# A change to a kernel

A Trainium2 kernel in raw Bass. Each change is traced through the code before it is run; then its result is given, and at the end why.

## The inputs

The reference program's inputs, by name, type and shape:

~~~text
x: float32 [4, 512, 512]
ctx_512: float32 [4, 512, 128]
g_xattn: float32 [2]
g_ffn: float32 [2]
L0_xattn_Wq: float32 [128, 128]
L0_xattn_Wk: float32 [128, 128]
L0_xattn_gamma_raw: float32 []
L0_ffn_router_w: float32 [512, 8]
L0_ffn_w_gate: float32 [8, 512, 256]
L0_ffn_w_up: float32 [8, 512, 256]
L0_ffn_w_down: float32 [8, 256, 512]
L0_ffn_sw_gate: float32 [512, 512]
L0_ffn_sw_up: float32 [512, 512]
L0_ffn_sw_down: float32 [512, 512]
L1_xattn_W_k: float32 [128, 128]
L1_xattn_b_k: float32 [128]
L1_xattn_ln_gamma: float32 [512]
L1_xattn_ln_beta: float32 [512]
L1_ffn_ln1_w: float32 [512]
L1_ffn_ln2_w: float32 [512]
L1_ffn_Wq: float32 [512, 512]
L1_ffn_Wk: float32 [512, 512]
L1_ffn_Wv: float32 [512, 512]
L1_ffn_Wo: float32 [512, 512]
L1_ffn_A: float32 [512, 16]
L1_ffn_B: float32 [16, 2048]
L1_ffn_W_in_base: float32 [2048, 512]
L1_ffn_W_up_base: float32 [2048, 512]
L1_ffn_W_down: float32 [512, 2048]
~~~

## The kernel

This version passes the check below. Parts that the changes do not touch are left out, as marked.

~~~python
from contextlib import ExitStack
import concourse.bass as bass
from concourse import mybir
P = 128
F32 = mybir.dt.float32
F32R = mybir.dt.float32r
BF16 = mybir.dt.bfloat16
U32 = mybir.dt.uint32
I32 = mybir.dt.int32
ALU = mybir.AluOpType
ACT = mybir.ActivationFunctionType
AX = mybir.AxisListType.X
B, N, D = 4, 512, 512
C = 128
T = B * N // P
R = N // P
DC = D // P
# ... lines 18 to 24 left out
VT = 7
ST = T - VT
GROUPS = (slice(0, (ST + 1) // 2), slice((ST + 1) // 2, ST))
E_ = 8
UH = 256
HC = UH // P
MOE_UNITS = E_ + 2
KV_EPS = 1e-6
KV_SCALE = N ** -0.5
HEADS = 16
HD = D // HEADS
RK = 16
F_ = 2048
MLP_UNITS = F_ // UH
ATT_SCALE = 1.0 / HD ** 0.5
# ... lines 40 to 47 left out
        self.sem, self.value = sem, 0
def linked(eng, count):
    def step(ins):
        count.value += 1
        ins.then_inc(count.sem, 1)
        eng.wait_ge(count.sem, count.value)
    return step
def chained(eng, sem, start):
    count = [start]
    def step(ins):
        count[0] += 1
        ins.then_inc(sem, 1)
        eng.wait_ge(sem, count[0])
    return step
# ... lines 62 to 67 left out
        def sem(name):
            return ctx.enter_context(nc.semaphore(name))
        bank = ctx.enter_context(nc.psum_tensor("bank", [P, 8, 512], F32))
        x = sb("x", [P, T, D])
        ident = sb("ident", [P, P])
# ... lines 73 to 104 left out
    x, bank, ident, gates, tg, gam = g["x"], g["bank"], g["ident"], g["gates"], g["tg"], g["gam"]
    stats, mv, half, rstd, nmr, sm1 = g["stats"], g["mv"], g["half"], g["rstd"], g["nmr"], g["sm1"]
    with ExitStack() as scope:
        def s_(name, shape, dt=F32):
            return sb(name, shape, dt, scope)
        S = s_("sim", [P, T, N])
# ... lines 111 to 126 left out
        sel = s_("selc", [P, T])
# ... lines 128 to 145 left out
        cst = sem("gr_constants")
# ... lines 147 to 329 left out
    x, bank, ident, tg, stats, mv = g["x"], g["bank"], g["ident"], g["tg"], g["stats"], g["mv"]
    half, rstd, nmr, sm1 = g["half"], g["rstd"], g["nmr"], g["sm1"]
    with ExitStack() as scope:
        def s_(name, shape, dt=F32):
            return sb(name, shape, dt, scope)
        xT_hi = s_("moe_xT_hi", [P, DC, B * N], F32R)
        xT_lo = s_("moe_xT_lo", [P, DC, B * N], F32R)
# ... lines 337 to 472 left out
def gated_units(nc, s_, sem, tag, x, bank, xT_hi, xT_lo, units, source, coefs=None, gate=None, mod=None):
# ... lines 474 to 503 left out
    with nc.Block() as block:
# ... lines 505 to 608 left out
        def _(dve):
# ... lines 610 to 612 left out
            def hidden(n, tb):
# ... lines 614 to 618 left out
                for c in range(HC):
                    dve.wait_ge(hhi_r, 2 * n + c + 1)
                    dve.tensor_tensor(h_lo[:, tb % 2, c, :], hid[:, c, :], h_hi[:, tb % 2, c, :].bitcast(F32),
                                      ALU.subtract).then_inc(hlo_r, 1)
# ... lines 623 to 641 left out
def phase_kv(nc, sb, sem, g):
    x, bank, ident, tg, stats, mv = g["x"], g["bank"], g["ident"], g["tg"], g["stats"], g["mv"]
    half, rstd, nmr, sm1 = g["half"], g["rstd"], g["nmr"], g["sm1"]
    with ExitStack() as scope:
        def s_(name, shape, dt=F32):
            return sb(name, shape, dt, scope)
# ... lines 648 to 654 left out
        xn = s_("kv_xn", [P, R, D])
# ... lines 656 to 679 left out
        ot_r = sem("kv_outT_ready")
# ... lines 681 to 686 left out
        mx_r = sem("kv_max_ready")
        ex_r = sem("kv_exp_ready")
        x_r = sem("kv_x_ready")
        with nc.Block() as block:
            @block.sync
            def _(sp):
                sp.dma_start(ctxT[:], g["ctxT_in"].rearrange("c (b n) -> c b n", b=B)).then_inc(w_in, 16)
                sp.dma_start(wk[:], g["WkT"]).then_inc(w_in, 16)
                sp.dma_start(bk[:], g["b_k"].unsqueeze(1)).then_inc(w_in, 16)
# ... lines 696 to 698 left out
            def _(pe):
                pe.wait_ge(w_in, 80)
                for b in range(B):
# ... lines 702 to 721 left out
                    if b >= 1:
                        pe.wait_ge(ot_r, b)
# ... lines 724 to 726 left out
                    pe.wait_ge(ot_r, b + 1)
# ... lines 728 to 733 left out
            def _(act):
                act.wait_ge(ln_r, 1)
                act.wait_ge(w_in, 80)
                def prepare(b):
# ... lines 738 to 746 left out
                    for r in range(R):
                        t = R * b + r
                        act.activation(xn[:, r, :], x[:, t, :], ACT.Identity, bias=nmr[:, t:t + 1],
                                       scale=rstd[:, t:t + 1]).then_inc(xn_r, 1)
                    for c in range(DC):
# ... lines 752 to 754 left out
                        act.activation(xnT[:, c, :], bank[:, (c + 2) % 4, :], ACT.Copy).then_inc(xt_r, 1)
                    act.wait_ge(ot_p, b + 1)
                    act.activation(outT[:, b % 2, :], bank[:, 2, :], ACT.Copy).then_inc(ot_r, 1)
                def soften(b):
# ... lines 759 to 761 left out
                    for r in range(R):
                        act.activation(y[:, r, :], bank[:, 4 + r, :], ACT.Identity, bias=sn[:, r:r + 1],
                                       scale=sr[:, r:r + 1]).then_inc(y_r, 1)
                    act.wait_ge(mx_r, b + 1)
                    if b >= 1:
                        act.wait_ge(x_r, R * b)
                    for r in range(R):
                        act.activation(ex[:, r, :], yb[:, r, :], ACT.Exp, bias=nmax[:, r:r + 1],
                                       accum_out=total[:, r:r + 1]).then_inc(ex_r, 1)
# ... lines 771 to 774 left out
            def _(pool):
# ... lines 776 to 780 left out
                for b in range(B):
# ... lines 782 to 785 left out
                    step(pool.tensor_scalar(sv[:], smv[:, :, 1], KV_SCALE * KV_SCALE, KV_EPS, ALU.mult, ALU.add))
# ... lines 787 to 790 left out
                    for r in range(R):
                        pool.wait_ge(yg_r, R * b + r + 1)
                        if b >= 1 and r == 0:
                            pool.wait_ge(ex_r, R * b)
                        pool.tensor_tensor(yb[:, r, :], y[:, r, :], beta[:], ALU.add).then_inc(yb_r, 1)
            @block.vector
            def _(dve):
# ... lines 798 to 805 left out
                for b in range(B):
# ... lines 807 to 817 left out
                    for r in range(R):
                        dve.wait_ge(yb_r, R * b + r + 1)
                        if b >= 1 and r == 0:
                            dve.wait_ge(ex_r, R * b)
                        last = dve.reduce_max(nmax[:, r:r + 1], yb[:, r, :], AX)
                    step(last)
                    dve.tensor_scalar(nmax[:], nmax[:], -1.0, None, ALU.mult).then_inc(mx_r, 1)
                    dve.wait_ge(ex_r, R * b + R)
                    if b >= 1:
                        dve.wait_ge(x_r, R * b)
                    step(dve.reciprocal(share[:], total[:]))
                    step(dve.tensor_scalar(share[:], share[:], tg[:, 1:2], None, ALU.mult))
                    for r in range(R):
                        t = R * b + r
                        dve.scalar_tensor_tensor(x[:, t, :], ex[:, r, :], share[:, r:r + 1], x[:, t, :],
                                                 ALU.mult, ALU.add).then_inc(x_r, 1)
def phase_attention_mlp(nc, sb, sem, g):
    x, bank, ident, tg, stats, mv = g["x"], g["bank"], g["ident"], g["tg"], g["stats"], g["mv"]
    half, rstd, nmr, sm1 = g["half"], g["rstd"], g["nmr"], g["sm1"]
    with ExitStack() as scope:
        def s_(name, shape, dt=F32):
            return sb(name, shape, dt, scope)
        n_sc = s_("n_scale", [P, T])
        n_bi = s_("n_bias", [P, T])
        mod = s_("mod", [P, T, RK])
# ... lines 843 to 847 left out
def phase_attention(nc, s_, sem, g):
    x, bank, ident, tg, stats, mv = g["x"], g["bank"], g["ident"], g["tg"], g["stats"], g["mv"]
    half, rstd, nmr, sm1 = g["half"], g["rstd"], g["nmr"], g["sm1"]
    n_sc, n_bi, r_sc, r_bi, mod = g["n_sc"], g["n_bi"], g["r_sc"], g["r_bi"], g["mod"]
    GH = P // HD
    GB = HEADS // GH
    US = GH * R
    KQ = 3 * HD
    raw = s_("at_raw", [P, 2, DC, D])
    wq_hi = s_("at_wq_hi", [P, DC, D], F32R)
    wq_lo = s_("at_wq_lo", [P, DC, D], F32R)
    wk_hi = s_("at_wk_hi", [P, DC, D], F32R)
    wk_lo = s_("at_wk_lo", [P, DC, D], F32R)
    wu_hi = s_("at_wu_hi", [P, DC, HEADS * RK], F32R)
    wu_lo = s_("at_wu_lo", [P, DC, HEADS * RK], F32R)
    A = s_("at_A", [P, DC, RK])
    woa = s_("at_woa", [P, DC, GH, RK])
    ln1 = s_("at_ln1", [P, DC])
    xn = s_("at_n", [P, R, D])
    xT_hi = s_("at_xT_hi", [P, DC, N], F32R)
    xT_lo = s_("at_xT_lo", [P, DC, N], F32R)
    q_hi = s_("at_q_hi", [P, N], F32R)
    q_lo = s_("at_q_lo", [P, N], F32R)
    k_hi = s_("at_k_hi", [P, N], F32R)
# ... lines 872 to 879 stand in the diff
    ident_r = s_("at_ident", [P, P], F32R)
# ... lines 881 to 889 stand in the diff
    woa_p, woa_r = sem("at_woa_done"), sem("at_woa_ready")
    wu_p, wu_h, wu_l = sem("at_wu_done"), sem("at_wu_hi_ready"), sem("at_wu_lo_ready")
    wqk_h, wqk_l = sem("at_wqk_hi_ready"), sem("at_wqk_lo_ready")
    cst = sem("at_constants_ready")
    n_r = sem("at_n_ready")
    xt_p, xt_h, xt_l = sem("at_xT_transposed"), sem("at_xT_hi_ready"), sem("at_xT_lo_ready")
    q_p, q_h, q_l = sem("at_q_done"), sem("at_q_hi_ready"), sem("at_q_lo_ready")
    k_p, k_h, k_l = sem("at_k_done"), sem("at_k_hi_ready"), sem("at_k_lo_ready")
    u_p, u_r = sem("at_U_done"), sem("at_U_ready")
    qk_in = [sem(f"at_qk_of_head{j}_placed") for j in range(GH)]
    s_p, mx_r = sem("at_scores_done"), sem("at_max_ready")
# ... lines 901 to 909 stand in the diff
    def each_step(step):
        step(-2, 2, True, False, False)
        step(-1, 3, True, True, False)
        return lambda b, last: [step(GB * b + oc, oc, not (last and oc >= 2), not (last and oc == 3), True)
                                for oc in range(GB)]
    def run(eng, step):
        batch = each_step(step)
# ... lines 917 to 932 stand in the diff
            sp.dma_start(raw[:, 1], g["Wv"].rearrange("(c p) d -> p c d", p=P)).then_inc(v_in, 16)
# ... lines 934 to 945 stand in the diff
                    at_least(sp, q_l, G + 3)
                    at_least(sp, k_l, G + 3)
                if probs:
                    at_least(sp, st_p, US * G + R * (j + 1) + ST_LEAD)
                hp = slice(j * HD, (j + 1) * HD)
                for k, (pq, pk) in enumerate(((q_hi, k_hi), (q_lo, k_hi), (q_hi, k_lo))):
                    rows = slice(k * HD, (k + 1) * HD)
# ... lines 953 to 975 stand in the diff
                step(pool.affine_select(out=mask_f[:], in_=mask_f[:], compare_op=ALU.is_ge, fill=MASKED, base=0,
                                        pattern=[[-sign, P]], channel_multiplier=sign))
                step(pool.tensor_copy(dst[:], mask_f[:]))
            pool.tensor_copy(ident_r[:], ident[:]).then_inc(cst, 1)
# ... lines 980 to 983 left out
            step(pool.tensor_scalar(sm1[:], sm1[:], 1.0, KV_EPS, ALU.mult, ALU.add))
            step(pool.tensor_tensor(sm1[:], sm1[:], half[:], ALU.pow))
            step(pool.tensor_tensor(n_sc[:], rstd[:], sm1[:], ALU.mult))
            step(pool.tensor_tensor(n_bi[:], nmr[:], sm1[:], ALU.mult))
            step(pool.tensor_scalar(r_sc[:], rstd[:], tg[:, 3:4], 1.0, ALU.mult, ALU.add))
            pool.tensor_scalar(r_bi[:], nmr[:], tg[:, 3:4], 0.0, ALU.mult, ALU.add).then_inc(ln_r, 1)
# ... lines 990 to 999 stand in the diff
                    last = pe.matmul(bank[:, 2, m * RK:(m + 1) * RK], raw[:, 0, c, m * P:(m + 1) * P], A[:, c, :],
                                     start=c == 0, stop=c == DC - 1)
            last.then_inc(woa_p, 1)
            pe.wait_ge(v_in, 16)
            pe.wait_ge(woa_r, 1)
            for d in range(DC):
                for m in range(DC):
                    last = pe.matmul(bank[:, 3 + d, m * GH * RK:(m + 1) * GH * RK], raw[:, 1, m, d * P:(d + 1) * P],
                                     woa[:, m], start=True, stop=True)
                last.then_inc(wu_p, 1)
# ... lines 1010 to 1053 stand in the diff
                if qt == 0:
                    at_least(pe, qk_in[h], 96 * (G + 2))
                at_least(pe, mx_r, US * (G + 1) + s - 1)
# ... lines 1057 to 1113 stand in the diff
            act.sem_inc(ex_r, EX_LEAD)
            for d in range(DC):
                act.wait_ge(wu_p, d + 1)
                act.activation(wu_hi[:, d, :], bank[:, 3 + d, 0:HEADS * RK], ACT.Copy).then_inc(wu_h, 1)
            act.wait_ge(q_in, 32)
            act.activation(wq_hi[:], raw[:, 0], ACT.Copy)
            act.activation(wk_hi[:], raw[:, 1], ACT.Copy).then_inc(wqk_h, 1)
            act.wait_ge(w_in, 48)
            def normalise(b):
                at_least(act, xt_p, DC * b)
                act.wait_ge(ln_r, 1)
                for r in range(R):
                    act.activation(xn[:, r, :], x[:, bass.ds(R * b + r, 1), :].rearrange("p o d -> p (o d)"),
                                   ACT.Identity, bias=n_bi[:, bass.ds(R * b + r, 1)],
                                   scale=n_sc[:, bass.ds(R * b + r, 1)]).then_inc(n_r, 1)
# ... lines 1129 to 1181 stand in the diff
            with act.Fori(0, B - 1) as b:
                turn[0] = b
                batch(b, False)
            batch(B - 1, True)
# ... lines 1186 to 1191 stand in the diff
            step_(last)
            for t in range(T):
                last = dve.bn_aggr(mv[:, t, :], stats[:, t, :])
            last.then_inc(st_r, 1)
            dve.wait_ge(woa_p, 1)
            dve.wait_ge(cst, 1)
            for j in range(GH):
                rows = slice(j * HD, (j + 1) * HD)
                last = dve.tensor_copy(woa[rows, :, j, :], bank[rows, 2, 0:DC * RK].rearrange("p (m r) -> p m r", r=RK))
            last.then_inc(woa_r, 1)
            for d in range(DC):
                dve.wait_ge(wu_h, d + 1)
                dve.tensor_tensor(wu_lo[:, d, :], bank[:, 3 + d, 0:HEADS * RK], wu_hi[:, d, :].bitcast(F32),
                                  ALU.subtract).then_inc(wu_l, 1)
# ... lines 1206 to 1221 stand in the diff
                if at == 0:
# ... lines 1223 to 1257 stand in the diff
                now[0] = b
                batch(b, False)
            now[0] = B - 1
            batch(B - 1, True)
def phase_mlp(nc, s_, sem, g):
    x, bank, ident, tg = g["x"], g["bank"], g["ident"], g["tg"]
    n_sc, n_bi, r_sc, r_bi, mod = g["n_sc"], g["n_bi"], g["r_sc"], g["r_bi"], g["mod"]
    xT_hi = s_("ml_xT_hi", [P, DC, B * N], F32R)
    xT_lo = s_("ml_xT_lo", [P, DC, B * N], F32R)
    b_stack = s_("ml_b_stack", [96, F_], F32R)
    m_stack = s_("ml_m_stack", [96, B * N], F32R)
    with ExitStack() as inner:
        def i_(name, shape, dt=F32):
            return inner.enter_context(nc.sbuf_tensor(name, shape, dt))
        xn = i_("ml_n", [P, R, D])
        ln2 = i_("ml_ln2", [P, DC])
        A = i_("ml_A", [P, DC, RK])
        A_hi = i_("ml_A_hi", [P, DC, RK], F32R)
        A_lo = i_("ml_A_lo", [P, DC, RK], F32R)
        b_raw = i_("ml_b_raw", [96, F_])
        m_rows = i_("ml_m_rows", [P, T, 3, 32])
        m_hi = i_("ml_m_hi", [96, 512], F32R)
# ... lines 1280 to 1286 left out
        n_r = sem("ml_n_ready")
        xt_p = sem("ml_xT_transposed")
        xt_h = sem("ml_xT_hi_ready")
        xt_l = sem("ml_xT_lo_ready")
# ... lines 1291 to 1293 left out
        mt_p = sem("ml_mT_done")
        mh_r = sem("ml_m_hi_ready")
        ms_r = sem("ml_m_stack_ready")
        with nc.Block() as block:
            @block.sync
            def _(sp):
# ... lines 1300 to 1302 left out
                for k in range(3):
                    sp.dma_start(b_raw[32 * k:32 * k + RK, :], g["B_in"]).then_inc(b_in, 16)
            @block.gpsimd
            def _(pool):
# ... lines 1307 to 1309 left out
                pool.tensor_tensor(A_lo[:], A[:], A_hi[:].bitcast(F32), ALU.subtract).then_inc(a_l, 1)
            @block.scalar
            def _(act):
                act.activation(mod[:], mod[:], ACT.Tanh).then_inc(th_r, 1)
                act.wait_ge(w_in, 32)
                act.activation(A_hi[:], A[:], ACT.Copy).then_inc(a_h, 1)
                act.wait_ge(b_in, 48)
                act.activation(b_stack[:], b_raw[:], ACT.Copy).then_inc(bst_h, 1)
                for b in range(B):
                    if b >= 1:
                        act.wait_ge(xt_p, DC * b)
                    for r in range(R):
                        t = R * b + r
                        act.activation(xn[:, r, :], x[:, t, :], ACT.Identity, bias=n_bi[:, t:t + 1],
                                       scale=n_sc[:, t:t + 1]).then_inc(n_r, 1)
                        act.wait_ge(n_r, t + 1)
                        act.activation(x[:, t, :], x[:, t, :], ACT.Identity, bias=r_bi[:, t:t + 1],
                                       scale=r_sc[:, t:t + 1])
                    for c in range(DC):
                        act.wait_ge(xt_p, DC * b + c + 1)
                        act.activation(xT_hi[:, c, b * N:(b + 1) * N], bank[:, c, :], ACT.Copy,
                                       scale=ln2[:, c:c + 1]).then_inc(xt_h, 1)
                for b in range(B):
                    act.wait_ge(mt_p, b + 1)
                    if b >= 1:
                        act.wait_ge(ms_r, b)
                    act.activation(m_hi[:], bank[0:96, 5 + b % 2, :], ACT.Copy).then_inc(mh_r, 1)
            @block.tensor
            def _(pe):
                for b in range(B):
                    pe.wait_ge(n_r, R * b + R)
                    for c in range(DC):
                        if b >= 1:
                            pe.wait_ge(xt_l, DC * b + c - 3)
                        for r in range(R):
                            last = pe.transpose(bank[:, c, r * P:(r + 1) * P], xn[:, r, c * P:(c + 1) * P], ident[:])
# ... lines 1346 to 1348 left out
                    pe.wait_ge(xt_l, DC * b + DC)
                    for r in range(R):
                        t = R * b + r
                        at = slice(t * P, (t + 1) * P)
                        passes = [(a, w, c) for c in range(DC) for a, w in ((xT_hi, A_hi), (xT_hi, A_lo), (xT_lo, A_hi))]
                        for q, (a, w, c) in enumerate(passes):
# ... lines 1355 to 1358 left out
                for b in range(B):
# ... lines 1360 to 1364 left out
                    last.then_inc(mt_p, 1)
            @block.vector
            def _(dve):
# ... lines 1368 to 1372 left out
                for b in range(B):
                    for c in range(DC):
                        dve.wait_ge(xt_h, DC * b + c + 1)
                        at = slice(b * N, (b + 1) * N)
                        dve.scalar_tensor_tensor(xT_lo[:, c, at], bank[:, c, :], ln2[:, c:c + 1],
                                                 xT_hi[:, c, at].bitcast(F32), ALU.mult, ALU.subtract).then_inc(xt_l, 1)
# ... lines 1379 to 1385 left out
                dve.tensor_copy(m_rows[:, :, 2, 0:RK], m_rows[:, :, 0, 0:RK]).then_inc(m_r, 1)
                for b in range(B):
                    dve.wait_ge(mh_r, b + 1)
                    at = slice(b * 512, (b + 1) * 512)
                    dve.tensor_copy(m_stack[0:64, at], m_hi[0:64, :].bitcast(F32))
                    dve.tensor_tensor(m_stack[64:96, at], bank[64:96, 5 + b % 2, :], m_hi[64:96, :].bitcast(F32),
                                      ALU.subtract).then_inc(ms_r, 1)
    def source(u, p, loop):
        at = bass.ds(u * UH, UH)
# ... lines 1395 to 1397 left out
    gated_units(nc, s_, sem, "ml", x, bank, xT_hi, xT_lo, MLP_UNITS, source, gate=tg[:, 3:4], mod=(b_stack, m_stack))
# ... lines 1399 to 1429 left out
~~~

## The check

Each version is built for the chip and then run in the instruction-level simulator with its race detector on. The run must end, and the outputs must be finite and agree with the reference within bounds. A version can fail by a data race, a semaphore race, a deadlock, NaN or inf, wrong values, a read of memory that it has not written, or a refusal by the build. The simulator fills memory that was never written with NaN and refuses most reads of bytes that still belong to an earlier tile. The race detector takes semaphore waits and drains, with what follows from them, as order. Queue order serves between TensorE's matmuls and transposes, except in the row-tile case below; on another engine it does not order a compute instruction's write after an earlier compute instruction's read, whatever the distance. It also counts as data races, when nothing orders them, two engines on one PSUM bank and 32-partition quadrant, reads included; two matmuls from different row tiles of one tiling mode into one bank and quadrant; and two Pool instructions in which different Q7 cores both read or both write the same 16 partitions, the cores being counted from each operand's start partition. A wait on an engine's compute instruction covers its earlier compute instructions. Most reads of SBUF or PSUM bytes last written under another tensor's name are refused, padding included.

## Change 1, to the kernel above

~~~diff
--- before.py
+++ after.py
@@ -872,8 +872,12 @@
     k_lo = s_("at_k_lo", [P, N], F32R)
     Q = s_("at_Q", [KQ + 2, 2, GH, N], F32R)
     K = s_("at_K", [KQ + 2, 2, GH, N], F32R)
-    U = s_("at_U", [P, GB, R, GH, RK + 1])
-    ones = s_("at_ones", [P, GH * N])
+    U = s_("at_U", [P, R, HEADS, RK])
+    UC = 2 * RK + 1
+    OC = RK + 1
+    V = s_("at_V", [P, 2, R, GH, 2 * UC], F32R)
+    ones = s_("at_ones", [P, N])
+    sel = s_("at_sel", [2 * UC, 2 * OC])
     mask_f = s_("at_mask_f", [P, P])
     mask = s_("at_mask", [P, P], F32R)
     maskT = s_("at_maskT", [P, P], F32R)
@@ -881,9 +885,12 @@
     mx = s_("at_max", [P, 2, US // 2])
     m_hi = s_("at_m_hi", [US // 2, 2, P], F32R)
     m_lo = s_("at_m_lo", [US // 2, 2, P], F32R)
-    pT = s_("at_probsT", [P, 3, N])
-    rto = s_("at_rtotal", [P, US])
-    ou = s_("at_out", [P, US, RK])
+    pT = s_("at_probsT", [P, 4, N])
+    p_hi = s_("at_probsT_hi", [P, 4, N], F32R)
+    p_lo = s_("at_probsT_lo", [P, 4, N], F32R)
+    oT = s_("at_outT", [2 * UC, 2, N])
+    rto = s_("at_rtotal", [P, R, 2])
+    ou = s_("at_out", [P, R, 2, RK])
     red = s_("at_red", [P, R, RK])
     w_in, v_in, q_in = sem("at_small_arrived"), sem("at_values_arrived"), sem("at_queries_arrived")
     st_r, ln_r = sem("at_stats_ready"), sem("at_scales_ready")
@@ -901,9 +908,12 @@
     mt_p, m_h, m_l = sem("at_maxT_done"), sem("at_m_hi_ready"), sem("at_m_lo_ready")
     m_in = [sem(f"at_m_of_half{h}_placed") for h in range(2)]
     st_p, ex_r = sem("at_scoresT_done"), sem("at_probsT_ready")
-    o_p, o_r = sem("at_pv_done"), sem("at_out_ready")
+    ph_r, pl_r = sem("at_probs_hi_ready"), sem("at_probs_lo_ready")
+    v_h, v_r = sem("at_V_hi_ready"), sem("at_V_ready")
+    o_p, ot_r, sl_p, o_r = sem("at_pv_done"), sem("at_outT_ready"), sem("at_out_turned"), sem("at_out_ready")
     och = sem("at_out_chain")
-    ST_LEAD, EX_LEAD, O_LEAD, OR_LEAD = 1, 2, US + 1, 2
+    ST_LEAD, EX_LEAD, O_LEAD, OR_LEAD, PL_LEAD, SL_LEAD, M_LEAD = 1, 2, 4, 2, 4, 2, 16
+    TAIL = 8
     def at_least(eng, s, value):
         if not isinstance(value, int) or value > 0:
             eng.wait_ge(s, value)
@@ -917,16 +927,17 @@
         with eng.Fori(0, B - 1) as b:
             batch(b, False)
         batch(B - 1, True)
-    def bank_of(oc, project, use):
-        first = {2: 0, 3: 1, 0: 0, 1: 1}[oc]
-        if project:
-            order = (["x0", "x1", "x2", "x3"] if oc == 2 else []) + ["q", "k", "m0", "u", "m1"]
-        else:
-            order = ["m0", "m1"]
-        return (first + order.index(use)) % 2
+    def late(G, oc, s, lag):
+        u = s - lag
+        if 0 <= u < US:
+            return G, oc, u
+        return (G - 1, oc - 1, u + US) if u < 0 and oc > 0 else None
+    BANK = {"m1": 1, "x0": 0, "x1": 1, "x2": 0, "x3": 1, "q": 0, "k": 1, "m0": 0, "u0": 1, "u1": 0}
     with nc.Block() as block:
         @block.sync
         def _(sp):
+            sp.sem_inc(m_in[0], M_LEAD)
+            sp.sem_inc(m_in[1], M_LEAD)
             sp.dma_start(raw[:, 0], g["Wo"].rearrange("(c p) o -> p c o", p=P)).then_inc(w_in, 16)
             sp.dma_start(A[:], g["A_in"].rearrange("(c p) r -> p c r", p=P)).then_inc(w_in, 16)
             sp.dma_start(ln1[:], g["ln1_w"]).then_inc(w_in, 16)
@@ -934,12 +945,11 @@
             sp.wait_ge(wu_p, DC)
             sp.dma_start(raw[:, 0], g["WqT"].rearrange("(c p) o -> p c o", p=P)).then_inc(q_in, 16)
             sp.dma_start(raw[:, 1], g["WkT1"].rearrange("(c p) o -> p c o", p=P)).then_inc(q_in, 16)
-            def place_max(G, oc, h):
-                at_least(sp, m_l, 2 * (G + 1) + h + 1)
-                at_least(sp, st_p, US * G + ST_LEAD)
+            def place_max(group, par, h):
+                at_least(sp, m_l, 2 * group + h + 1)
                 rows = slice(GH // 2 * h, GH // 2 * (h + 1))
                 for row, part in ((KQ, m_hi), (KQ + 1, m_lo)):
-                    sp.dma_start(Q[row:row + 1, (oc + 1) % 2, rows, :].rearrange("o j t -> o (j t)").bitcast(F32),
+                    sp.dma_start(Q[row:row + 1, par, rows, :].rearrange("o j t -> o (j t)").bitcast(F32),
                                  part[:, h, :].bitcast(F32)).then_inc(m_in[h], 16)
             def place_qk(G, oc, probs, j):
                 if j == 0:
@@ -953,23 +963,37 @@
                     sp.dma_start(Q[rows, oc % 2, j, :].bitcast(F32), pq[hp, :].bitcast(F32)).then_inc(qk_in[j], 16)
                     sp.dma_start(K[rows, oc % 2, j, :].bitcast(F32), pk[hp, :].bitcast(F32)).then_inc(qk_in[j], 16)
             def step(G, oc, project, maxima, probs):
+                if probs:
+                    place_max(G, oc % 2, 1)
                 if maxima:
-                    place_max(G, oc, 0)
+                    place_max(G + 1, (oc + 1) % 2, 0)
                 if project:
                     for j in range(GH):
                         place_qk(G, oc, probs, j)
-                if maxima:
-                    place_max(G, oc, 1)
             run(sp, step)
         @block.gpsimd
         def _(pool):
             step = linked(pool, g["pool_chain"])
             pool.memset(woa[:], 0.0).then_inc(cst, 1)
-            pool.memset(U[:], 1.0).then_inc(cst, 1)
             step(pool.memset(mod[:], 0.0))
-            step(pool.memset(ones[KQ:KQ + 2, :], 1.0))
-            step(pool.tensor_copy(K[KQ:KQ + 2, 0].rearrange("p j t -> p (j t)"), ones[KQ:KQ + 2, :]))
-            step(pool.tensor_copy(K[KQ:KQ + 2, 1].rearrange("p j t -> p (j t)"), ones[KQ:KQ + 2, :]))
+            step(pool.memset(ones[:], 1.0))
+            for par in range(2):
+                for j in range(GH):
+                    step(pool.tensor_copy(K[KQ:KQ + 2, par, j, :], ones[KQ:KQ + 2, :]))
+            pool.sem_inc(cst, 1)
+            zeros = pT[:].rearrange("p s n -> p (s n)")
+            step(pool.memset(zeros, 0.0))
+            for par in range(2):
+                step(pool.tensor_copy(V[:, par].rearrange("p r h c -> p (r h c)"), zeros[:, 0:R * GH * 2 * UC]))
+                for h in range(GH):
+                    at = UC * (h % 2) + RK
+                    step(pool.tensor_copy(V[:, par, :, h, at:at + 1], ones[:, 0:R].unsqueeze(2)))
+            step(pool.memset(sel[:], 0.0))
+            for h in range(2):
+                for row, cols in ((UC * h, OC), (UC * h + OC, RK)):
+                    at = sel[:, OC * h:OC * h + cols]
+                    step(pool.affine_select(out=at, in_=at, compare_op=ALU.not_equal, fill=1.0, base=-row,
+                                            pattern=[[-1, cols]], channel_multiplier=1))
             pool.sem_inc(cst, 1)
             for dst, sign in ((mask, 1), (maskT, -1)):
                 step(pool.memset(mask_f[:], 0.0))
@@ -990,10 +1014,42 @@
             pool.wait_ge(wqk_h, 1)
             pool.tensor_tensor(wq_lo[:], raw[:, 0], wq_hi[:].bitcast(F32), ALU.subtract)
             pool.tensor_tensor(wk_lo[:], raw[:, 1], wk_hi[:].bitcast(F32), ALU.subtract).then_inc(wqk_l, 1)
+            def values(G, oc):
+                of, par = (oc + 1) % GB, (oc + 1) % 2
+                if of == 0:
+                    at_least(pool, u_r, G + 1 + R)
+                at_least(pool, o_p, US * G + O_LEAD)
+                pool.wait_ge(cst, 4)
+                for part in range(2):
+                    for j in range(GH):
+                        own = U[:, :, of * GH + j, :]
+                        hi = V[:, par, :, j, UC * (j % 2):UC * (j % 2) + RK]
+                        lo = V[:, par, :, j, UC * (j % 2) + OC:UC * (j % 2) + UC]
+                        if part == 0:
+                            last = pool.tensor_copy(hi, own)
+                        else:
+                            last = pool.tensor_tensor(lo, own, hi.bitcast(F32), ALU.subtract)
+                    last.then_inc((v_h, v_r)[part], 1)
+                    if part == 0:
+                        at_least(pool, v_h, G + 2)
+            def probs_hi(G, s):
+                k = s % R
+                at_least(pool, o_p, US * G + s - 3 + O_LEAD)
+                at_least(pool, ex_r, US * G + s + 1 + EX_LEAD)
+                pool.wait_ge(cst, 4)
+                pool.tensor_copy(p_hi[:, s % 4, k * P:], pT[:, s % 4, k * P:]).then_inc(ph_r, 1)
+            def group(G, oc, project, maxima, probs):
+                if maxima:
+                    values(G, oc)
+                if probs:
+                    for s in range(US):
+                        probs_hi(G, s)
+            run(pool, group)
         @block.tensor
         def _(pe):
             pe.sem_inc(st_p, ST_LEAD)
             pe.sem_inc(o_p, O_LEAD)
+            pe.sem_inc(sl_p, SL_LEAD)
             pe.wait_ge(w_in, 48)
             for m in range(DC):
                 for c in range(DC):
@@ -1010,44 +1066,41 @@
             pe.wait_ge(wu_l, DC)
             pe.wait_ge(wqk_l, 1)
             pe.wait_ge(cst, 4)
-            def turn_x(G, oc, c):
-                nb4 = G + 2
-                at_least(pe, n_r, nb4 + R)
-                at_least(pe, *((u_r, G + 2), (m_l, 2 * G + 2), (xt_l, nb4 + 1), (xt_l, nb4 + 2))[c])
+            def turn_x(G, c):
+                at_least(pe, n_r, G + 2 + R)
+                at_least(pe, *((m_l, 2 * G + 1), (m_l, 2 * G + 2), (xt_l, G + 3), (xt_l, G + 4))[c])
                 for r in range(R):
-                    last = pe.transpose(bank[:, bank_of(oc, True, f"x{c}"), r * P:(r + 1) * P],
-                                        xn[:, r, c * P:(c + 1) * P], ident[:])
+                    last = pe.transpose(bank[:, BANK[f"x{c}"], r * P:(r + 1) * P], xn[:, r, c * P:(c + 1) * P], ident[:])
                 last.then_inc(xt_p, 1)
             def project(G, oc, which, part, parts):
                 heads = (oc + 2) % GB
-                if part == 0:
+                if part == 0 and which == "q":
                     if oc == 2:
                         at_least(pe, xt_l, G + 2 + DC)
-                    if which == "q":
-                        at_least(pe, u_r, G + 2)
-                    elif which == "k":
-                        at_least(pe, m_l, 2 * G + 2)
+                    elif oc == 3:
+                        at_least(pe, u_r, G + 1 + R)
                     else:
-                        at_least(pe, k_l, G + 3)
-                to = bank_of(oc, True, which)
-                if which == "u":
-                    passes = [(a, w, c, r) for r in range(R) for c in range(DC)
-                              for a, w in ((xT_hi, wu_hi), (xT_hi, wu_lo), (xT_lo, wu_hi))]
-                else:
-                    w_h, w_l = (wq_hi, wq_lo) if which == "q" else (wk_hi, wk_lo)
-                    passes = [(w, a, c, 0) for c in range(DC) for w, a in ((w_h, xT_hi), (w_h, xT_lo), (w_l, xT_hi))]
-                for n in range(part * len(passes) // parts, (part + 1) * len(passes) // parts):
-                    l, m, c, r = passes[n]
-                    first, final = n % 12 == 0, n % 12 == 11
-                    if which == "u":
-                        gr = GH * RK
-                        last = pe.matmul(bank[:, to, r * gr:(r + 1) * gr], l[:, c, r * P:(r + 1) * P],
-                                         m[:, c, heads * gr:(heads + 1) * gr], start=first, stop=final)
-                    else:
-                        last = pe.matmul(bank[:, to, :], l[:, c, heads * P:(heads + 1) * P], m[:, c, :],
-                                         start=first, stop=final)
+                        at_least(pe, m_l, 2 * G + 1)
+                if part == 0 and which == "k" and oc != 2:
+                    at_least(pe, m_l, 2 * G + 2)
+                w_h, w_l = (wq_hi, wq_lo) if which == "q" else (wk_hi, wk_lo)
+                passes = [(w, a, c) for c in range(DC) for w, a in ((w_h, xT_hi), (w_h, xT_lo), (w_l, xT_hi))]
+                for n in range(part * 12 // parts, (part + 1) * 12 // parts):
+                    w, a, c = passes[n]
+                    last = pe.matmul(bank[:, BANK[which], :], w[:, c, heads * P:(heads + 1) * P], a[:, c, :],
+                                     start=n == 0, stop=n == 11)
                 if part == parts - 1:
-                    last.then_inc({"q": q_p, "k": k_p, "u": u_p}[which], 1)
+                    last.then_inc(q_p if which == "q" else k_p, 1)
+            def project_values(G, r):
+                if r == 0:
+                    at_least(pe, k_l, G + 3)
+                if r == 2:
+                    at_least(pe, m_l, 2 * G + 3)
+                for n, (a, w, c) in enumerate([(a, w, c) for c in range(DC)
+                                               for a, w in ((xT_hi, wu_hi), (xT_hi, wu_lo), (xT_lo, wu_hi))]):
+                    last = pe.matmul(bank[:, BANK[f"u{r // 2}"], r % 2 * 256:(r % 2 + 1) * 256],
+                                     a[:, c, r * P:(r + 1) * P], w[:, c, :], start=n == 0, stop=n == 11)
+                last.then_inc(u_p, 1)
             def scores(G, oc, s):
                 h, qt = s // R, s % R
                 keys, par = (qt + 1) * P, (oc + 1) % 2
@@ -1057,57 +1110,61 @@
                 pe.matmul(bank[:, 2 + s % 2, 0:keys], Q[0:KQ, par, h, qt * P:keys], K[0:KQ, par, h, 0:keys],
                           start=True, stop=False)
                 pe.matmul(bank[:, 2 + s % 2, qt * P:keys], ident_r[:], mask[:], start=False, stop=True).then_inc(s_p, 1)
-            def turn_max(G, oc, project_, hf):
-                at_least(pe, mx_r, US * (G + 1) + US // 2 * (hf + 1))
-                if hf == 0:
-                    at_least(pe, *((q_l, G + 3) if project_ else (u_r, G + 2)))
-                else:
-                    at_least(pe, m_l, 2 * (G + 1) + (1 if project_ else 0))
-                pe.transpose(bank[0:US // 2, bank_of(oc, project_, f"m{hf}"), 0:P], mx[:, hf, :], ident[:])\
-                  .then_inc(mt_p, 1)
+            def turn_max(group, hf, last_use):
+                at_least(pe, *last_use)
+                at_least(pe, mx_r, US * group + US // 2 * (hf + 1))
+                pe.transpose(bank[0:US // 2, BANK[f"m{hf}"], 0:P], mx[:, hf, :], ident[:]).then_inc(mt_p, 1)
             def scores_T(G, oc, s):
-                h, qt = s // R, s % R
-                par = oc % 2
+                h, k = s // R, s % R
+                par, at = oc % 2, slice(k * P, (k + 1) * P)
                 if s % (US // 2) == 0:
-                    at_least(pe, m_in[s // (US // 2)], 32 * (G + 1))
+                    at_least(pe, m_in[s // (US // 2)], 32 * (G + 1) + M_LEAD)
                 at_least(pe, ex_r, US * G + s - 1 + EX_LEAD)
-                for k in range(qt + 1):
-                    pe.matmul(bank[:, 4 + s % 2, k * P:(k + 1) * P], K[:, par, h, k * P:(k + 1) * P],
-                              Q[:, par, h, qt * P:(qt + 1) * P], start=True, stop=k < qt)
-                pe.matmul(bank[:, 4 + s % 2, qt * P:(qt + 1) * P], ident_r[:], maskT[:], start=False, stop=True)\
-                  .then_inc(st_p, 1)
+                pe.matmul(bank[:, 4 + s % 2, k * P:], K[:, par, h, at], Q[:, par, h, k * P:], start=True, stop=False)
+                pe.matmul(bank[:, 4 + s % 2, at], ident_r[:], maskT[:], start=False, stop=True).then_inc(st_p, 1)
             def product(G, oc, s):
-                h, qt = s // R, s % R
-                at_least(pe, ex_r, US * G + s + 1 + EX_LEAD)
+                h, k = s // R, s % R
+                hf, of = s // (US // 2), s % (US // 2)
                 if s == 0:
-                    at_least(pe, u_r, G + 1)
-                    at_least(pe, o_r, G - 1 + OR_LEAD)
-                for k in range(qt + 1):
-                    last = pe.matmul(bank[:, 6 + oc % 2, s * (RK + 1):(s + 1) * (RK + 1)], pT[:, s % 3, k * P:(k + 1) * P],
-                                     U[:, oc, k, h, :], start=k == 0, stop=k == qt)
+                    at_least(pe, v_r, G + 1)
+                if of == 0:
+                    at_least(pe, o_r, 2 * (G - 1) + hf + 1 + OR_LEAD)
+                at_least(pe, pl_r, US * G + s + 1 + PL_LEAD)
+                for n, part in enumerate((p_hi, p_lo)):
+                    last = pe.matmul(bank[0:2 * UC, 6 + hf, k * P:], V[:, oc % 2, k, h, :], part[:, s % 4, k * P:],
+                                     start=of == 0 and n == 0, stop=of == US // 2 - 1 and n == 1)
                 last.then_inc(o_p, 1)
+            def turn_out(G, hf):
+                at_least(pe, ot_r, 2 * G + hf + 1)
+                for r in range(R):
+                    last = pe.matmul(bank[:, 6 + hf, r * 2 * OC:(r + 1) * 2 * OC], oT[:, hf, r * P:(r + 1) * P], sel[:],
+                                     start=True, stop=True)
+                last.then_inc(sl_p, 1)
             def step(G, oc, project_, maxima, probs):
-                for s in range(US + 2):
+                for s in range(US + (TAIL if probs and oc == 3 else 0)):
                     if maxima and s < US:
                         scores(G, oc, s)
                     if probs and s < US:
                         scores_T(G, oc, s)
-                    if probs and s >= 2:
-                        product(G, oc, s - 2)
+                    if probs and late(G, oc, s, 3):
+                        product(*late(G, oc, s, 3))
+                    if probs and late(G, oc, s, 14) and late(G, oc, s, 14)[2] % (US // 2) == 0:
+                        group, _, of = late(G, oc, s, 14)
+                        turn_out(group, of // (US // 2))
+                    if probs and s == 1:
+                        turn_max(G, 1, (k_l, G + 2) if oc != 3 else (u_r, G + 3) if project_ else (m_l, 2 * G))
                     if project_:
-                        late = 3 if oc == 2 else 0
+                        start = 4 if oc == 2 else 1
                         if oc == 2 and s < 4:
-                            turn_x(G, oc, s)
-                        if 1 + late <= s < 5 + late:
-                            project(G, oc, "q", s - 1 - late, 4)
-                        elif 5 + late <= s < 9 + late:
-                            project(G, oc, "k", s - 5 - late, 4)
+                            turn_x(G, s)
+                        if start <= s < start + 4:
+                            project(G, oc, "q", s - start, 4)
+                        elif start + 4 <= s < start + 8:
+                            project(G, oc, "k", s - start - 4, 4)
                     if maxima and s == (12 if project_ and oc == 2 else 10):
-                        turn_max(G, oc, project_, 0)
-                    if project_ and US - 3 <= s < US:
-                        project(G, oc, "u", s - US + 3, 3)
-                    if maxima and s == US + 1:
-                        turn_max(G, oc, project_, 1)
+                        turn_max(G + 1, 0, (q_l, G + 3) if project_ else (m_l, 2 * G + 1))
+                    if project_ and oc == 2 and 12 <= s < US:
+                        project_values(G, s - 12)
             run(pe, step)
         @block.scalar
         def _(act):
@@ -1129,53 +1186,59 @@
             def x_hi(G, oc, c):
                 at_least(act, xt_p, G + 2 + c + 1)
                 if c == 0:
-                    at_least(act, u_p, G + 2)
-                act.activation(xT_hi[:, c, :], bank[:, bank_of(oc, True, f"x{c}"), :], ACT.Copy,
+                    at_least(act, k_p, G + 2)
+                act.activation(xT_hi[:, c, :], bank[:, BANK[f"x{c}"], :], ACT.Copy,
                                scale=ln1[:, c:c + 1]).then_inc(xt_h, 1)
             def qk_hi(G, oc, which):
                 done, dst, ready = (q_p, q_hi, q_h) if which == "q" else (k_p, k_hi, k_h)
                 for j in range(GH):
                     at_least(act, qk_in[j], 96 * (G + 2))
                 at_least(act, done, G + 3)
-                act.activation(dst[:], bank[:, bank_of(oc, True, which), :], ACT.Copy).then_inc(ready, 1)
-            def u_copy(G, oc):
-                at_least(act, cst, 2) if isinstance(G, int) and G == -2 else None
-                at_least(act, o_p, US * (G - 1) + O_LEAD)
-                at_least(act, u_p, G + 3)
-                act.activation(U[:, (oc + 2) % GB, :, :, 0:RK],
-                               bank[:, bank_of(oc, True, "u"), 0:R * GH * RK].rearrange("p (r h k) -> p r h k", r=R, h=GH),
-                               ACT.Copy).then_inc(u_r, 1)
-            def max_hi(G, oc, project_, hf):
-                at_least(act, m_in[hf], 32 * (G + 1))
-                at_least(act, mt_p, 2 * (G + 1) + hf + 1)
-                act.activation(m_hi[:, hf, :], bank[0:US // 2, bank_of(oc, project_, f"m{hf}"), 0:P], ACT.Copy,
-                               scale=-1.0).then_inc(m_h, 1)
+                act.activation(dst[:], bank[:, BANK[which], :], ACT.Copy).then_inc(ready, 1)
+            def u_copy(G, hf):
+                if hf == 0:
+                    at_least(act, v_r, G + 2)
+                at_least(act, u_p, G + 4 + 2 * hf)
+                act.activation(U[:, 2 * hf:2 * hf + 2].rearrange("p r h k -> p (r h k)"), bank[:, BANK[f"u{hf}"], :],
+                               ACT.Copy).then_inc(u_r, 2)
+            def max_hi(group, hf):
+                at_least(act, m_in[hf], 32 * group + M_LEAD)
+                at_least(act, mt_p, 2 * group + hf + 1)
+                act.activation(m_hi[:, hf, :], bank[0:US // 2, BANK[f"m{hf}"], 0:P], ACT.Copy, scale=-1.0)\
+                   .then_inc(m_h, 1)
             def probs_T(G, oc, s):
-                keys = (s % R + 1) * P
-                at_least(act, o_p, US * G + s - 2 + O_LEAD)
+                k = s % R
+                at_least(act, pl_r, US * G + s - 3 + PL_LEAD)
                 at_least(act, st_p, US * G + s + 1 + ST_LEAD)
-                act.activation(pT[:, s % 3, 0:keys], bank[:, 4 + s % 2, 0:keys], ACT.Exp, scale=ATT_SCALE)\
+                act.activation(pT[:, s % 4, k * P:], bank[:, 4 + s % 2, k * P:], ACT.Exp, scale=ATT_SCALE)\
                    .then_inc(ex_r, 1)
+            def out_copy(G, hf):
+                at_least(act, sl_p, 2 * (G - 1) + hf + 1 + SL_LEAD)
+                at_least(act, o_p, US * G + US // 2 * (hf + 1) + O_LEAD)
+                act.activation(oT[:, hf, :], bank[0:2 * UC, 6 + hf, :], ACT.Copy).then_inc(ot_r, 1)
             def step(G, oc, project_, maxima, probs):
-                late = 3 if oc == 2 else 0
-                for s in range(US):
-                    if probs:
+                after = 3 if oc == 2 else 0
+                for s in range(US + (TAIL if probs and oc == 3 else 0)):
+                    if probs and s < US:
                         probs_T(G, oc, s)
+                    if probs and late(G, oc, s, 12) and late(G, oc, s, 12)[2] % (US // 2) == 0:
+                        group, _, of = late(G, oc, s, 12)
+                        out_copy(group, of // (US // 2))
+                    if probs and s == 1:
+                        max_hi(G, 1)
                     if project_:
                         if oc == 2 and s < 4:
                             x_hi(G, oc, s)
-                        if s == 5 + late:
+                        if s == 5 + after:
                             qk_hi(G, oc, "q")
-                        if s == 9 + late:
+                        if s == 9 + after:
                             qk_hi(G, oc, "k")
                     if maxima and s == (12 if project_ and oc == 2 else 10):
-                        max_hi(G, oc, project_, 0)
+                        max_hi(G + 1, 0)
                     if oc == 1 and s == 13 and not isinstance(G, int):
                         normalise(turn[0] + 1)
-                if project_:
-                    u_copy(G, oc)
-                if maxima:
-                    max_hi(G, oc, project_, 1)
+                    if project_ and oc == 2 and s in (14, 15):
+                        u_copy(G, s - 14)
             normalise(0)
             turn = [0]
             batch = each_step(step)
@@ -1186,6 +1249,7 @@
         @block.vector
         def _(dve):
             dve.sem_inc(o_r, OR_LEAD)
+            dve.sem_inc(pl_r, PL_LEAD)
             step_ = linked(dve, g["vector_chain"])
             for t in range(T):
                 last = dve.bn_stats(stats[:, t, :], x[:, t, :])
@@ -1206,16 +1270,16 @@
             dve.wait_ge(w_in, 48)
             def x_lo(G, oc, c):
                 at_least(dve, xt_h, G + 2 + c + 1)
-                dve.scalar_tensor_tensor(xT_lo[:, c, :], bank[:, bank_of(oc, True, f"x{c}"), :], ln1[:, c:c + 1],
+                dve.scalar_tensor_tensor(xT_lo[:, c, :], bank[:, BANK[f"x{c}"], :], ln1[:, c:c + 1],
                                          xT_hi[:, c, :].bitcast(F32), ALU.mult, ALU.subtract).then_inc(xt_l, 1)
             def qk_lo(G, oc, which):
                 ready, hi, lo, done = (q_h, q_hi, q_lo, q_l) if which == "q" else (k_h, k_hi, k_lo, k_l)
                 at_least(dve, ready, G + 3)
-                dve.tensor_tensor(lo[:], bank[:, bank_of(oc, True, which), :], hi[:].bitcast(F32), ALU.subtract)\
+                dve.tensor_tensor(lo[:], bank[:, BANK[which], :], hi[:].bitcast(F32), ALU.subtract)\
                    .then_inc(done, 1)
-            def max_lo(G, oc, project_, hf):
-                at_least(dve, m_h, 2 * (G + 1) + hf + 1)
-                dve.scalar_tensor_tensor(m_lo[:, hf, :], bank[0:US // 2, bank_of(oc, project_, f"m{hf}"), 0:P], -1.0,
+            def max_lo(group, hf):
+                at_least(dve, m_h, 2 * group + hf + 1)
+                dve.scalar_tensor_tensor(m_lo[:, hf, :], bank[0:US // 2, BANK[f"m{hf}"], 0:P], -1.0,
                                          m_hi[:, hf, :].bitcast(F32), ALU.mult, ALU.subtract).then_inc(m_l, 1)
             def maximum(G, oc, s):
                 hf, at, keys = s // (US // 2), s % (US // 2), (s % R + 1) * P
@@ -1223,35 +1287,44 @@
                     at_least(dve, mt_p, 2 * (G + 1) + hf - 1)
                 at_least(dve, s_p, US * (G + 1) + s + 1)
                 dve.reduce_max(mx[:, hf, at:at + 1], bank[:, 2 + s % 2, 0:keys], AX).then_inc(mx_r, 1)
-            def finish(G, oc, b):
-                link = chained(dve, och, 4 * G)
-                dve.wait_ge(o_p, US * G + US + O_LEAD)
-                out = bank[:, 6 + oc % 2, 0:US * (RK + 1)].rearrange("p (s r) -> p s r", r=RK + 1)
-                link(dve.reciprocal(rto[:], out[:, :, RK]))
-                link(dve.tensor_tensor(ou[:], out[:, :, 0:RK], rto[:].unsqueeze(2).broadcast_to([P, US, RK]), ALU.mult))
+            def probs_lo(G, s):
+                k = s % R
+                at_least(dve, ph_r, US * G + s + 1)
+                dve.tensor_tensor(p_lo[:, s % 4, k * P:], pT[:, s % 4, k * P:], p_hi[:, s % 4, k * P:].bitcast(F32),
+                                  ALU.subtract).then_inc(pl_r, 1)
+            def finish(G, hf):
+                link = chained(dve, och, 8 * G + 4 * hf)
+                at_least(dve, sl_p, 2 * G + hf + 1 + SL_LEAD)
+                out = bank[:, 6 + hf, 0:R * 2 * OC].rearrange("p (r h c) -> p r h c", r=R, h=2)
+                link(dve.reciprocal(rto[:], out[:, :, :, RK]))
+                link(dve.tensor_tensor(ou[:], out[:, :, :, 0:RK], rto[:].unsqueeze(3).broadcast_to([P, R, 2, RK]),
+                                       ALU.mult))
                 dve.sem_inc(o_r, 1)
-                link(dve.tensor_reduce(red[:].rearrange("p q r -> p (q r)"), ou[:].rearrange("p (h q) r -> p (q r) h", h=GH),
-                                       op=ALU.add, axis=AX))
-                own = mod[:, bass.ds(R * b, R), :]
+                link(dve.tensor_tensor(red[:], ou[:, :, 0, :], ou[:, :, 1, :], ALU.add))
+                own = mod[:, bass.ds(R * now[0], R), :]
                 link(dve.tensor_tensor(own, own, red[:], ALU.add))
             def step(G, oc, project_, maxima, probs):
-                late = 3 if oc == 2 else 0
-                for s in range(US):
-                    if maxima:
+                after = 3 if oc == 2 else 0
+                for s in range(US + (TAIL if probs and oc == 3 else 0)):
+                    if maxima and s < US:
                         maximum(G, oc, s)
+                    if probs and late(G, oc, s, 2):
+                        group, _, of = late(G, oc, s, 2)
+                        probs_lo(group, of)
+                    if probs and late(G, oc, s, 15) and late(G, oc, s, 15)[2] % (US // 2) == 0:
+                        group, _, of = late(G, oc, s, 15)
+                        finish(group, of // (US // 2))
+                    if probs and s == 1:
+                        max_lo(G, 1)
                     if project_:
                         if oc == 2 and s < 4:
                             x_lo(G, oc, s)
-                        if s == 5 + late:
+                        if s == 5 + after:
                             qk_lo(G, oc, "q")
-                        if s == 9 + late:
+                        if s == 9 + after:
                             qk_lo(G, oc, "k")
                     if maxima and s == (12 if project_ and oc == 2 else 10):
-                        max_lo(G, oc, project_, 0)
-                if maxima:
-                    max_lo(G, oc, project_, 1)
-                if probs:
-                    finish(G, oc, now[0])
+                        max_lo(G + 1, 0)
             now = [0]
             batch = each_step(step)
             with dve.Fori(0, B - 1) as b:
~~~

### Trace

1. Hunks in order.
- Buffers: `U` becomes [P,R,HEADS,RK]; new `V` (F32R), `sel` [66,34], `p_hi`, `p_lo`, `oT`; `ones` [P,N]; `pT` gets four slots. UC=33, OC=17, US=16.
- Semaphores: new `ph_r, pl_r, v_h, v_r, ot_r, sl_p`; leads O=4, PL=4, SL=2, M=16.
- `late` and fixed `BANK` replace `bank_of`; SP adds M_LEAD to both `m_in`.
- `place_max`: loses the `st_p` wait; half 1 moves to the head of the next step.
- Pool: fills `V`, `sel`; adds a loop with `values`, `probs_hi`.
- PE: `project_values`, wide `scores_T`, `product` into `bank[0:66, 6+hf]`, `turn_out`.
- ACT: `u_copy` in halves, `out_copy`. DVE: `probs_lo`, `finish` per half.

2. `cst` count. Before: `woa` memset, `U` memset, `sem_inc`, `ident_r` copy, four in all. After: `woa` memset, two `sem_inc`, `ident_r` copy, again four. Each `sem_inc` follows a `step` wait, so `wait_ge(cst, 4)` stays reachable and covers `V`, `sel` and the zeroed `pT`.

3. Pool set-up. `V[:, par]` holds 4·4·66=1056 columns, inside the 2048 of `zeros`. `sel` rows 0..16, 17..32, 33..49, 50..65 map hi, ones and lo onto the 17 columns of each head. ACT first writes `pT` after `st_p`, which follows PE's `cst` wait, so the zero reads come first. `values` puts `v_h ≥ G+2` between hi and lo; G=-1 gives 1, the first increment.

4. Does dropping `st_p` from `place_max` expose `Q` rows 96..97? `place_max(G+1,(oc+1)%2,0)` overwrites rows last read by `scores_T` of group G-1. It waits `m_l ≥ 2G+3`, reached through `turn_max(G+1,0)` at s=10 or 12 of step G, on the PE queue behind those matmuls. Half 1 waits `m_l ≥ 2G+2`, from `turn_max(G,1)` at s=1 of step G, later than the reads of group G-2. Both are ordered.

5. `m_in` values. Each `place_max` issues two DMAs of 16 on top of a lead of 16, so settled values are 16, 48, 80. `scores_T` waits 32(G+1)+16: 48 for G=0, both DMAs. `max_hi(0,hf)` waits 16. Could the first DMA meet that instead of the lead? Those DMAs wait `m_l`, which follows `max_hi` itself, so only the lead can. `max_hi(1,0)` waits 48, and the next pair is issued only after it.

6. Banks 0 and 1, `m_l` rising in the order (0,0),(0,1),(1,0). After step G it stands at 2G+3.
- G=-2: x0..x3 wait `xt_l` 1, 2 for reuse; q waits `xt_l ≥ 4`; u0 waits `k_l ≥ 1`; u1 goes to bank 0 with `m_l ≥ -1` skipped. q_lo's read of bank 0 precedes k_lo on DVE, and the `k_l` wait at r=0 covers it.
- G=-1: q waits `u_r ≥ 4`, both halves; k follows on the PE queue. m0 waits `q_l ≥ 2`.
- G=0: m1 waits `k_l ≥ 2`; q waits `m_l ≥ 1`; k waits `m_l ≥ 2`.
- G=2: within s=1 `turn_max(2,1)` precedes `turn_x(2,1)`, which waits `m_l ≥ 6`; ACT runs `max_hi(2,1)` before `x_hi` c=1, so no cycle. u1 waits `m_l ≥ 7`, m0 of s=12.
- G=3: m1 waits `u_r ≥ G+3 = 6`. `u_r` is 4 after G=-2; hf=0 (bank 1) brings 6. Correct.
- G=15: m1 waits `m_l ≥ 30`, the previous bank 1 use (14,1).

7. `U` and `V`. `u_copy(2,0)` waits `v_r ≥ 4`: `values` for G=-1,0,1,2, all four readers of the old `U`. `values(3)` waits `u_r ≥ 8`. `values(G)` rewrites the parity read by group G-1 and waits `o_p ≥ 16G+4`, all its products. For oc=1..3 the last three products of G-1 run at s=0..2 of step G. They need `pl_r`, hence `probs_hi(G-1,·)`, already done before `values(G)` on Pool. `u_copy(2,0)` at s=14 thus finds `v_r` raised.

8. Probability slots, u=16G+s. `probs_T` waits `pl_r ≥ u+1`, meaning u-3 real increments: lo of u-4 has read the slot, and through `ph_r` hi has too. `probs_hi` waits product u-4 (`o_p ≥ u+1`); `probs_lo` inherits that through `ph_r`. Cycle test: PE at s waits exp(s-2), then lo(s-3). DVE at s runs `maximum(s)` and lo(s-2); lo(s-3) sits at s-1 and needs scores(s-1), hi(s-3) and product(s-7). With the tail, s reaches 23, so products to u=15 and lags 12, 14, 15 for u=8 (s=20, 22, 23) all fit.

9. Banks 6 and 7. Unit (G,hf): products at s=3..10 or 11..18, `out_copy` at 12 or 20, `turn_out` 14 or 22, `finish` 15 or 23. The first product waits `o_r ≥ 2G+hf+1`, that is 2(G-1)+hf+1 real finishes: unit (G-1,hf). `finish(G-1,0)` ran at s=15 of G-1; `finish(G-1,1)` at s=7 precedes s=11. `turn_out` waits `ot_r`. `out_copy` waits the earlier `turn_out` of that `oT` slot. ACT reads bank 6 while PE writes bank 7. `och` starts at 8G+4hf, four links each, in sequence. `rto`, `ou` reuse is covered by the links.

10. Accumulation. The first product has k=0, `start=True`, all 512 columns on 66 partitions. The Trainium skill, "PSUM — Partial Sum Buffer", states that such a matmul clears the bits of the bank over the written quadrants and sets those it writes; later ones add. Head parity picks columns of `V`, zeros elsewhere, so two heads stay apart. `turn_out` uses four self-contained matmuls on disjoint 34-column ranges. `project_values` finishes one 256-column group before the next starts. `finish` for late groups has oc>0 or the tail, so `now[0]` is the same batch.

11. `scores_T` now covers queries kP onward, with the mask on the diagonal block; the `Q` max rows for that head are placed. `place_qk` waits `st_p` per head, unchanged. The removed `u_p` wait in `x_hi` is replaced by `xt_p`, which follows the earlier u matmuls on the PE queue.

12. Legality. A 66-column F32R stationary operand at partition 0; the Trainium skill does not say anything on F32R widths or on Pool casting into F32R through strided single columns; `ident_r` shows the cast itself. No Pool operand is in PSUM. Is `ones` read safely? The `K` copies read partitions 96..97, `V` copies all 128, on different columns, each behind a `step` wait. In `values` and `probs_hi` all operands start at partition 0, so each core keeps its partitions.

13. Space per partition, visible: x 32 KiB, raw 16, wq/wk 32, wu 8, xn 8, xT 16, q/k 8, Q/K 32, U 4, V 8.25, ones 2, pT family 24, oT 4, small about 8: roughly 202 KiB, against about 179 before. Global tensors are left out, so the total cannot be formed. The Trainium skill, "SBUF — State Buffer", gives about 208 KiB usable; the margin is thin.

14. Weighing. No wait is found short or cyclic. The riskiest new access is `probs_lo` rewriting a `p_lo` slot, closed by `at_least(pool, o_p, US * G + s - 3 + O_LEAD)` through `ph_r`. Space and F32R legality at build remain the open risks. The forecast is a pass.

Verdict before the run: it passes the check (chance of passing: 62 in 100).

### Result

The version passed the check.

## Why change 1 passed

A near version failed with a data race:

~~~text
PsumBankConflict: PSUM bank conflict (core 0): Activation READ(bank) and the earlier PE WRITE(bank) both use PSUM bank 1, partitions 0-31, and nothing orders them: the earlier instruction is PE instruction #3433 and engine Activation is only synchronized with PE instructions through #3421.
Prior Instruction I-5790 :  PE Matmult out=[dt.float32@bank_set+768:[[4096, 128], [1, 256]]] in=[dt.float32r@at_wu_hi_set+768:[[1024, 128], [1, 256]], dt.float32r@at_xT_lo_set+1664:[[2048, 128], [1, 128]]] start_tensor_calc=False stop_tensor_calc=True tile_size=(128, 128) tile_position=(0, 0)  update:S[at_U_done]++1
[cut]
~~~

From that version to this one:

~~~diff
--- before.py
+++ after.py
@@ -1196,10 +1196,10 @@
                 at_least(act, done, G + 3)
                 act.activation(dst[:], bank[:, BANK[which], :], ACT.Copy).then_inc(ready, 1)
-            def u_copy(G, r):
-                if r == 0:
+            def u_copy(G, hf):
+                if hf == 0:
                     at_least(act, v_r, G + 2)
-                at_least(act, u_p, G + 3 + r)
-                act.activation(U[:, r].rearrange("p h k -> p (h k)"),
-                               bank[:, BANK[f"u{r // 2}"], r % 2 * 256:(r % 2 + 1) * 256], ACT.Copy).then_inc(u_r, 1)
+                at_least(act, u_p, G + 4 + 2 * hf)
+                act.activation(U[:, 2 * hf:2 * hf + 2].rearrange("p r h k -> p (r h k)"), bank[:, BANK[f"u{hf}"], :],
+                               ACT.Copy).then_inc(u_r, 2)
             def max_hi(group, hf):
                 at_least(act, m_in[hf], 32 * group + M_LEAD)
@@ -1238,7 +1238,6 @@
                     if oc == 1 and s == 13 and not isinstance(G, int):
                         normalise(turn[0] + 1)
-                    if project_ and oc == 2 and 13 <= s < US:
-                        for r in ((0,), (1,), (2, 3))[s - 13]:
-                            u_copy(G, r)
+                    if project_ and oc == 2 and s in (14, 15):
+                        u_copy(G, s - 14)
             normalise(0)
             turn = [0]
~~~

The fragile place is the `U` projection. `project_values` now puts two 256-column groups into one bank: `bank[:, BANK[f"u{r // 2}"], r % 2 * 256:(r % 2 + 1) * 256]`, so r=0,1 go to bank 1 and r=2,3 to bank 0. The line that keeps it right is `at_least(act, u_p, G + 4 + 2 * hf)` in `u_copy`. At G=-2 it asks for 2 (hf=0) and 4 (hf=1), so both groups of a bank are complete before ACT reads it.

The near version waited `G + 3 + r`, which is 1 for r=0 at G=-2. ACT could then read columns 0..255 of bank 1 while PE was still writing r=1 into columns 256..511. The message fits: I-5790 writes `bank_set+768` (bank 1, column 256), 256 wide, with `stop_tensor_calc=True` and the `at_U_done` update. #3433 minus #3421 is 12, one group of matmuls. The reading instruction is cut from the message, but the code fixes it: ACT is synchronized only through the end of the r=0 group, and `u_copy` for r=0 is its one read between that wait and the wait for r=1.

The rule stands in the message and in the Trainium skill, "PSUM — Partial Sum Buffer": two engines collide on one bank and quadrant even at disjoint columns. By that page the near version could raise a collision error and read wrong data on a chip where the two accesses overlap in time (not run). In the earlier kernel a single `u_p` increment followed the last of all four groups, and `u_copy` waited for it.

The trace in hindsight. The trace never tested the deciding wait, `u_p ≥ G + 4 + 2 * hf`: step 6 checked PE's reuse of banks 0 and 1 through `u_r`, step 7 the `v_r` wait, step 10 only the accumulation flags. Steps 4 to 9 closed the other risks. A false statement stands in step 12: "No Pool operand is in PSUM" holds, but "`V` copies all 128, on different columns" is wrong; the `K` copies read all N columns of `ones`, including 0..R-1, and the `step` waits order them. Step 11 is wrong about the edit to `x_hi`: the `u_p` wait is replaced by `at_least(act, k_p, G + 2)`, and the `xt_p` wait was there before, though it does cover the earlier u matmuls. Step 6's count of 2G+3 for `m_l` holds for G=-1 to 14 only; it is 0 after G=-2 and 32 after G=15. Step 13 rested on left-out globals. The result settles its space doubt and step 12's F32R doubt for the build and simulator; the chip is not run.

To carry over. When a change packs several matmul groups into column ranges of one PSUM bank, check that the evacuating engine's wait covers the last group written to that bank and quadrant, not only the group whose columns it reads.
